# A change to a kernel

A Trainium2 kernel in Tile. Each change is traced through the code before it is run; then its result is given, and at the end why.

## The inputs

From the reference program:

~~~python
kernel_name = 'mk_perceiver_d2_seqx_r4_8e91da'
~~~

The reference program's inputs, by name, type and shape:

~~~text
x: float32 [32, 64, 256]
ctx_1024: float32 [32, 1601, 256]
mask_BxS2_ik0: int32 [32, 1601]
L0_xattn_wq: float32 [256, 256]
L0_xattn_bq: float32 [256]
L0_xattn_wk: float32 [256, 256]
L0_xattn_bk: float32 [256]
L0_xattn_wv: float32 [256, 256]
L0_xattn_bv: float32 [256]
L0_xattn_wo: float32 [256, 256]
L0_xattn_bo: float32 [256]
L0_attn_basis_q: float32 [32, 256]
L0_attn_phase_q: float32 [256, 32]
L0_attn_amp_q: float32 [256, 32]
L0_attn_basis_k: float32 [32, 256]
L0_attn_phase_k: float32 [256, 32]
L0_attn_amp_k: float32 [256, 32]
L0_attn_basis_v: float32 [32, 256]
L0_attn_phase_v: float32 [256, 32]
L0_attn_amp_v: float32 [256, 32]
L0_attn_basis_o: float32 [32, 256]
L0_attn_phase_o: float32 [256, 32]
L0_attn_amp_o: float32 [256, 32]
L0_ffn_Wg: float32 [256, 1]
L0_ffn_Wq: float32 [256, 256]
L0_ffn_Wk: float32 [256, 256]
L0_ffn_Wv: float32 [256, 256]
L0_ffn_Wo: float32 [256, 256]
L1_xattn_q_w: float32 [256, 256]
L1_xattn_q_b: float32 [256]
L1_xattn_k_w: float32 [256, 256]
L1_xattn_k_b: float32 [256]
L1_xattn_v_w: float32 [256, 256]
L1_xattn_v_b: float32 [256]
L1_attn_ln_gamma: float32 [256]
L1_attn_ln_beta: float32 [256]
L1_attn_w_qkv: float32 [256, 3072]
L1_attn_w_out: float32 [1024, 256]
L1_attn_log_temp: float32 [1]
L1_ffn_Wq: float32 [256, 512]
L1_ffn_bq: float32 [512]
L1_ffn_bn_gamma: float32 [64]
L1_ffn_bn_beta: float32 [64]
L1_ffn_sub_key0: float32 [32, 32]
L1_ffn_sub_key1: float32 [32, 32]
L1_ffn_expert_down: float32 [256, 256]
L1_ffn_expert_up: float32 [256, 256]
~~~

## The kernel

This version passes the check below. Parts that the changes do not touch are left out, as marked.

~~~python
# ... lines 1 to 4 stand in the diff
from concourse import bass_isa, mybir
from concourse._compat import with_exitstack
from concourse.masks import make_identity
F32 = mybir.dt.float32
F32R = mybir.dt.float32r
BF16 = mybir.dt.bfloat16
I32 = mybir.dt.int32
AF = mybir.ActivationFunctionType
# ... lines 13 to 15 left out
DRAM = bass.MemoryType.DRAM
P = 128
NB, NQ, D = 32, 64, 256
NT = NB * NQ // P
NTOK = NB * NQ
NG = NB // 4
NK = 1601
NCH = (NK + P - 1) // P
NKP = NCH * P
NKE = 1608
# ... lines 26 to 35 stand in the diff
NEG = -1.0e30
def drain(steps):
    while True:
        try:
# ... lines 40 to 42 left out
class Kernel:
    def __init__(self, ctx, tc, ins, out):
        self.tc, self.nc, self.ins, self.out = tc, tc.nc, ins, out
        self.flip = 0
        nc = self.nc
        self.const = ctx.enter_context(tc.tile_pool(name="const", bufs=1))
# ... lines 49 to 51 left out
        self.identb = self.const.tile([P, P], BF16, tag="identb", name="identb")
        nc.vector.tensor_copy(self.identb, self.ident)
        self.mhalf = self.const.tile([P, 16], F32, tag="mhalf", name="mhalf")
        nc.gpsimd.memset(self.mhalf, -0.5)
        self.sc = ctx.enter_context(tc.tile_pool(name="sa1_sc", bufs=1))
        keep = ctx.enter_context(tc.tile_pool(name="keep", bufs=1, space=DRAM))
# ... lines 58 to 61 left out
    def evac(self, dst, src):
        self.flip ^= 1
        if self.flip:
            self.nc.scalar.copy(dst, src)
# ... lines 66 to 71 left out
        with self.nc.allow_non_contiguous_dma(reason="a bias, once"):
# ... lines 73 to 82 left out
    def load_weight_T(self, pool, ps, name):
        raw = pool.tile([P, 2, D], F32, tag="wraw", name=f"raw_{name}", bufs=2)
# ... lines 85 to 87 left out
            tp = ps.tile([P, 512], F32, tag="mm", name=f"tp_{name}_{ic}")
# ... lines 89 to 94 left out
    def inv_sqrt(self, pool, var, eps, name):
        nc = self.nc
        shape = list(var.shape)
# ... lines 98 to 116 left out
    def layernorm_T(self, pool, ps, dst, name):
        nc = self.nc
        mv, rstd = self.norm_stats(pool, self.X, name)
        for g in range(4):
            xn = pool.tile([P, 4, D], F32, tag="ln_xn", name=f"{name}_xn{g}", bufs=2)
            for i in range(4):
                t = 4 * g + i
                nc.vector.tensor_scalar(
                    xn[:, i, :], self.X[:, t, :], mv[:, t, 0:1], rstd[:, t : t + 1],
                    ALU.subtract, ALU.mult,
                )
            for cc in range(2):
                tp = ps.tile([P, 512], F32, tag="mm", name=f"{name}_tp{g}_{cc}")
# ... lines 130 to 134 left out
    def project(self, ps, w, xT, col, n, name):
        t = ps.tile([P, 512], F32, tag="mm", name=name)
        for cc in range(2):
            self.nc.tensor.matmul(
                t[:, :n], w[:, cc, col : col + P], xT[:, cc, :], start=(cc == 0), stop=(cc == 1)
            )
        return t
    def power(self, pool, v, name):
        nc = self.nc
        shape = list(v.shape)
        y = pool.tile(shape, F32, tag="rq_y", name=f"{name}_y")
        t = pool.tile(shape, F32, tag="rq_t", name=f"{name}_t")
        nc.gpsimd.tensor_tensor(y, v, self.mhalf[:, : shape[1]], ALU.pow)
        nc.gpsimd.tensor_tensor(t, y, y, ALU.mult)
        nc.gpsimd.tensor_tensor(t, t, v, ALU.mult)
        nc.gpsimd.tensor_scalar(t, t, -0.5, 1.5, ALU.mult, ALU.add)
        nc.gpsimd.tensor_tensor(y, y, t, ALU.mult)
        return y
    def rsqrt(self, pool, var, eps, name):
# ... lines 154 to 165 stand in the diff
        shape = list(ph.shape)
        c1 = 6.28125
        c2 = float.fromhex("0x1.fb5p-10")
        c3 = 2.0 * math.pi - c1 - c2
        n = pool.tile(shape, F32, tag=tags[0], name=f"{name}_n")
        r = pool.tile(shape, F32, tag=tags[1], name=f"{name}_r")
        nc.vector.tensor_scalar(n, ph, 1.0 / (2.0 * math.pi), MAGIC, ALU.mult, ALU.add)
        nc.vector.tensor_scalar(n, n, MAGIC, None, ALU.subtract)
# ... lines 174 to 179 left out
    WNAMES = (
# ... lines 181 to 183 left out
    def load_x(self, t, n):
        xin = self.ins["x"].rearrange("b q d -> (b q) d").rearrange("(t p) d -> p t d", p=P)
        self.nc.sync.dma_start(self.X[:, t : t + n, :], xin[:, t : t + n, :])
    def biases(self, wp, n, which):
        b = self.WNAMES[n][3]
        got = []
        for x in which:
# ... lines 191 to 196 stand in the diff
    def stream_setup(self, wp, bg, bank):
# ... lines 198 to 211 stand in the diff
            self.load_natural(ph[:, :, sl], ins[f"L0_attn_phase_{x}"])
            self.load_natural(am[:, :, sl], ins[f"L0_attn_amp_{x}"])
            nc.sync.dma_start(bas[sl], ins[f"L0_attn_basis_{x}"])
            yield
        self.wff = [self.load_weight(wp, f"L0_ffn_W{x}") for x in "qkvo"]
        self.wg = self.load_cols(wp, ins["L0_ffn_Wg"].rearrange("n o -> (n o)"), 2, "wg")
        self.own = wp.tile([P, 4], F32, tag="own", name="own")
# ... lines 219 to 223 left out
        self.blk = wp.tile([P, P], F32, tag="blk", name="blk")
        nc.gpsimd.memset(self.blk, 0.0)
        for h in (slice(0, 64), slice(64, P)):
            nc.gpsimd.memset(self.blk[h, h], 1.0)
        self.blkb = wp.tile([P, P], BF16, tag="blkb", name="blkb")
        nc.vector.tensor_copy(self.blkb, self.blk)
        yield
        self.eye = wp.tile([P, NQ], BF16, tag="eye", name="eye")
        nc.vector.tensor_tensor(self.eye, self.ident[:, :64], self.ident[:, 64:], ALU.add)
        tri = bg.tile([P, P], F32, tag="oT", name="tri")
# ... lines 234 to 238 left out
        self.tri = wp.tile([P, NQ], BF16, tag="tri", name="tri64")
        for h in (slice(0, 64), slice(64, P)):
# ... lines 241 to 250 left out
        tp = bank("set_wt")
# ... lines 252 to 255 left out
        tp = bank("set_wo")
# ... lines 257 to 263 left out
        tp = bank("set_bt")
# ... lines 265 to 313 left out
            t = bg.tile([P, D], F32, tag="sp", name=f"sa1_{x}_t")
# ... lines 315 to 331 left out
    def weight_max(self, bg, which, got):
        nc = self.nc
        for i, (src, _) in enumerate(self.weight_pieces(which)):
            shape = [P] + list(src.shape)[1:]
            w = bg.tile(shape, F32, tag="sp", name=f"{which}_a{i}")
# ... lines 337 to 344 left out
    def weight_grid(self, which, got, bank):
        part = self.part_max(self.sc, got, f"{which}_am")
# ... lines 347 to 352 left out
    def weight_round(self, bg, which):
        nc = self.nc
        for i, (src, dst) in enumerate(self.weight_pieces(which)):
            shape = [P] + list(src.shape)[1:]
            w = bg.tile(shape, F32, tag="sp", name=f"{which}_b{i}")
# ... lines 358 to 369 left out
    def twice_normed(self, small, bg, t):
        nc = self.nc
        h = bg.tile([P, D], F32, tag="sp", name=f"sa1_h{t}")
        for i, src in enumerate((self.X[:, t, :], h)):
# ... lines 374 to 381 left out
            nc.vector.tensor_scalar(h, src, mv[:, 0, 0:1], rstd, ALU.subtract, ALU.mult)
# ... lines 383 to 394 left out
    def stream(self):
        nc, tc, ins = self.nc, self.tc, self.ins
        with ExitStack() as ctx:
            def pool(tag, bufs=1, **kw):
                return ctx.enter_context(tc.tile_pool(name=f"st_{tag}", bufs=bufs, **kw))
            wp = pool("wp")
            dram = pool("dram", space=DRAM)
            inp = pool("in", 2)
            kq = pool("kq")
            kp_ = pool("kst")
            vp_ = pool("v")
            pt = pool("pt", 3)
            small = pool("s", 4)
            work = pool("w", 2)
            bg = pool("bg", 1)
            dkv = pool("dk", 4, space=DRAM)
            dq = pool("dq", 2, space=DRAM)
            ps_t = pool("pst", 2, space=PSUM)
            ps_m = pool("psm", 5, space=PSUM)
            ps_a = pool("psa", 1, space=PSUM)
            ctx.enter_context(tc.manual_schedule())
            self.rows = dram.tile([NB, NKP], BF16, tag="rows", name="rows")
            self.wscale = {}
            acc = ps_a.tile([P, 8, NQ], F32, tag="acc", name="acc")
# ... lines 419 to 426 stand in the diff
                return ps_m.tile([P, 512], F32, tag="mm", name=name)
            def normed(g, name):
                x = self.X[:, 2 * g : 2 * g + 2, :]
                st = small.tile([P, 2, 6], F32, tag="st", name=f"{name}_st{g}")
# ... lines 431 to 438 left out
                for t in range(2):
                    nc.vector.tensor_scalar(
                        xn[:, t, :], x[:, t, :], mv[:, t, 0:1], rstd[:, t : t + 1],
                        ALU.subtract, ALU.mult,
                    )
                yield
                tp = bank(f"{name}_xt{g}")
# ... lines 446 to 451 left out
                xT = bg.tile([P, 2, 2 * P], F32, tag="xT", name=f"{name}_xT{g}")
                nc.scalar.copy(xT, tp.rearrange("p (c n) -> p c n", c=2))
                yield
                return xT
# ... lines 456 to 465 left out
            def queries(n, g):
                name = f"xa{n}"
                if g == 0 and n == 1:
                    self.load_natural(self.wq, ins[self.WNAMES[n][0]])
                xT = yield from normed(g, name)
                qp = project(None, self.wq, xT, f"{name}_qp{g}")
# ... lines 472 to 480 left out
                nc.gpsimd.tensor_tensor(qf, qf, qs[:, 0], ALU.subtract)
                yield
                nc.vector.tensor_copy(qs[:, 1], qf)
                nc.gpsimd.tensor_tensor(qs[:, 2], qf, qs[:, 1], ALU.subtract)
# ... lines 485 to 487 left out
                qd = dq.tile([3, D, 2 * P], BF16, tag="qd", name=f"{name}_qd{g}")
                nc.sync.dma_start(qd.rearrange("s (c p) n -> p s c n", p=P), qs)
                waiting[0] = True
# ... lines 491 to 508 stand in the diff
                        tp[:, 4 * q4 : 4 * q4 + 4, :].rearrange("p h d -> p (h d)"),
                        raw[:, 2 * q4 : 2 * q4 + 2, :].rearrange("p b q -> p (b q)"), self.ident,
# ... lines 511 to 533 stand in the diff
            def finish(n, t):
                name = f"xa{n}_{t}"
                raw = bg.tile([P, 8, NQ], F32, tag="fraw", name=f"{name}_raw")
                nc.scalar.copy(raw, acc)
                yield
                yield
                o = yield from heads_out(raw, name, raw[:, :4])
                nc.vector.tensor_tensor(o, o, self.bv[n], ALU.add)
# ... lines 542 to 546 left out
                oT = yield from flipped(o, name, raw[:, 4:])
                ao = bank(f"{name}_ao")
                for c in range(2):
                    nc.tensor.matmul(
                        ao[:, :D], oT[:, c, :], self.wo[:, c, :], start=(c == 0), stop=(c == 1)
                    )
                nc.vector.tensor_tensor(o, ao[:, :D], self.bo, ALU.add)
                nc.vector.tensor_tensor(x, x, o, ALU.add)
                yield
            def attention(g, name, qT, kT, mask, out):
# ... lines 557 to 569 left out
                for t in range(2):
# ... lines 571 to 573 left out
                    for s in range(2):
                        sp = bank(f"{name}_s{g}_{t}_{s}").rearrange(
# ... lines 576 to 593 left out
                        sp = sp.rearrange("p c h k -> p (c h) k")
                        mx = small.tile([P, 8], F32, tag="mx8", name=f"{name}_mx{g}_{t}_{s}")
                        nc.vector.tensor_reduce(mx, sp, AX.X, ALU.max)
                        nc.vector.tensor_tensor(
                            e[:, s], sp, mx.unsqueeze(2).to_broadcast([P, 8, NQ]), ALU.subtract
# ... lines 599 to 603 left out
                    for s in range(2):
                        tp = bank(f"{name}_tp{g}_{t}_{s}").rearrange("p (a n) -> p a n", n=P)
# ... lines 606 to 611 left out
                        nc.scalar.copy(pT[:, 4 * s : 4 * s + 4, :], tp)
                        yield
                    av = bank(f"{name}_av{g}_{t}").rearrange("p (s q) -> p s q", q=NQ)
                    for b in range(2):
                        for q4 in range(4):
                            for hh in range(4):
                                j = hh % 2
                                r = slice(64 * j, 64 * j + 64)
                                pp = 4 * (q4 % 2 ^ b) + 2 * (q4 // 2) + hh // 2
                                nc.tensor.matmul(
                                    av[32 * hh : 32 * hh + 32, 2 * q4 + b, :],
                                    self.v2[r, 2 * t + b, (4 * q4 + hh) // 2, :],
                                    pT[r, pp, 64 * b : 64 * b + 64], start=True, stop=True,
                                )
# ... lines 626 to 633 stand in the diff
                nc_ = len(w)
                for b in range(4):
                    for j in range(2):
                        for cc in range(nc_):
                            nc.tensor.matmul(
                                vp[64 * j : 64 * j + 64, b, :],
                                xT[cc][:, b * NQ : (b + 1) * NQ],
# ... lines 641 to 643 left out
                nc.scalar.copy(
                    self.v2[:, :, :, :16], vp.rearrange("p b (a d) -> p b a d", d=16)
                )
            def self0(g):
                xT = yield from normed(g, "sa0")
                rp = bank(f"sa0_rp{g}")
                for cc in range(2):
                    nc.tensor.matmul(
                        rp[: 3 * NH, : 2 * P], self.basT[:, cc, : 3 * NH], xT[:, cc, :],
                        start=(cc == 0), stop=(cc == 1),
                    )
                rT = bg.tile([3 * NH, 2 * P], F32, tag="oT", name=f"sa0_rT{g}")
                nc.scalar.copy(rT, rp[: 3 * NH, : 2 * P])
                yield
                qp = bank(f"sa0_qp{g}").rearrange("p (c n) -> p c n", c=2)
                for c in range(2):
                    nc.tensor.matmul(
                        qp[:, c, :], self.wT[:NH, c * P : (c + 1) * P], rT[:NH],
# ... lines 662 to 677 left out
                def out(t, oT):
                    rp = bank(f"sa0_ro{g}_{t}")
# ... lines 680 to 693 left out
            def ffn0(g):
                xT = yield from normed(g, "ff0")
# ... lines 696 to 702 left out
                def two(tag):
# ... lines 704 to 788 left out
            def load(i, raw=None):
                if raw is None:
                    raw = inp.tile([P, 2, KG], F32, tag="raw", name=f"raw{i}", bufs=3)
# ... lines 792 to 799 left out
            def split(i):
                raw, n = raws.pop(i), 2 * width(i)
                hi = inp.tile([P, 2, KG], F32R, tag="chi", name=f"chi{i}", bufs=3)
                lo = inp.tile([P, 2, KG], F32R, tag="clo", name=f"clo{i}", bufs=3)
# ... lines 804 to 808 left out
            kds, vs, ksts, cuts, loads, due = {}, {}, {}, [], [], []
# ... lines 810 to 819 left out
            def tick(b=-1):
                if b < 0:
                    due[:], rest = loads[:], due[:]
                    del loads[:]
                    for one in rest:
                        one()
                left = 2
                for one in list(cuts):
                    work = one[1] == "work"
                    if one[0] > b and work:
                        if left == 0:
                            continue
                        left -= 1
                    while True:
                        one[1] = next(one[2], None)
                        if one[1] is None:
                            cuts.remove(one)
                        if one[1] is None or one[0] > b:
# ... lines 838 to 840 left out
            def parted(i, x, quick):
# ... lines 842 to 846 left out
                nc.scalar.copy(ks[:, 0, :, :m], x)
                eng.tensor_tensor(x, x, ks[:, 0, :, :m], ALU.subtract)
                eng.tensor_tensor(ks[:, 2, :, :m], x, upper(x), ALU.subtract)
                if not quick:
                    yield "wait"
                    yield "work"
                nc.scalar.copy(ks[:, 1, :, :m], upper(x))
# ... lines 854 to 860 stand in the diff
                p, tag, k = (inp, "raw", 3) if n else (bg, ("kz", "kT")[x - 1], 1)
                raw = p.tile([P, 2, D], F32, tag=tag, name=f"wraw{n}_{x}", bufs=k)
# ... lines 863 to 869 stand in the diff
                parts = {0: split(0)}
                wk, wv = cut(wraw.pop(), 0, 1), None
                turn = len(seq) // 2
                def keys(i):
                    m = 2 * width(i)
                    hi, lo = parts[i]
# ... lines 876 to 882 stand in the diff
                    for oc in range(2):
                        j = 0
                        for w, x in ((0, hi), (1, hi), (0, lo)):
                            for cc in range(2):
# ... lines 887 to 891 left out
                    for oc in range(2):
                        nc.vector.tensor_scalar(
                            r[:, oc, :m], kp[:, oc, :m], self.bk[n][:, oc : oc + 1], None,
# ... lines 895 to 897 left out
                    cuts.append([seq[i][0][0], next(steps), steps, i])
                    return 12 * m
                def values(i):
                    hi, lo = parts.pop(i)
# ... lines 902 to 905 left out
                    for j, (b, c) in enumerate(seq[i]):
                        vs[b, c] = v[:, j]
                    vp = bank(f"vp{i}").rearrange("p (i d) -> p i d", i=2)
                    for i1 in range(2):
                        o = slice(i1 * w_, (i1 + 1) * w_)
                        j = 0
                        for cc in range(2):
                            for x, w in ((hi, 0), (hi, 1), (lo, 0)):
# ... lines 914 to 918 left out
                    nc.scalar.copy(
# ... lines 920 to 922 left out
                def fetched(i):
                    if i < len(seq) and i not in raws and i not in parts:
                        raws[i] = None
                        loads.append(lambda: loaded(i))
                def loaded(i):
                    through(NEVER, i - 1 if i == turn + 2 else i - 3)
                    raws[i] = load(i)
                def through(b, i):
                    for one in [x for x in cuts if x[0] == b and x[3] <= i]:
                        for _ in one[2]:
                            pass
                        cuts.remove(one)
                def second(x):
# ... lines 936 to 941 stand in the diff
                parts[1] = split(1)
                two = []
                for i in range(len(seq)):
                    through(NEVER, i)
                    for b in range(2 * NB):
                        through(b, i - 3)
                    yield keys(i)
                    if i + 2 < len(seq):
                        cuts.append([NEVER, "work", halved(i + 2), i + 2])
                    if i == 0:
                        wv = cut(wraw.pop(), 0, 2)
                    if i == turn - 2:
                        loads.append(lambda: second(1))
                    elif i == turn - 1:
                        wk = cut(two[0], 1, 1)
                        loads.append(lambda: second(2))
                        fetched(i + 3)
                    elif i == turn:
                        wv = cut(two[1], 1, 2)
                        fetched(i + 3)
                        fetched(i + 4)
                    elif i < 2 or i > 5:
# ... lines 964 to 966 left out
            def fetch(u):
                b, q4 = divmod(u, 4)
                while keyed.get(b, 0) < NCH:
                    made[0] += next(proj)
# ... lines 971 to 993 stand in the diff
                ksts[u] = k
            def tokens(u):
                b, q4 = divmod(u, 4)
                return qsts[b // 4], 4 * q4, slice((b % 4) * NQ, (b % 4 + 1) * NQ)
            def maxima(u):
                q, h0, tok = tokens(u)
                k = ksts[u]
                mx = small.tile([P, 2, 4], F32, tag="mx", name=f"mx{u}")
                for g, (k0, n) in enumerate(NATGROUPS):
                    sp = [bank(f"sp{u}_{a}_{g}") for a in range(2)]
                    for a in range(2):
                        r = slice(64 * a, 64 * a + 64)
# ... lines 1006 to 1012 stand in the diff
                            mx[:, a, g : g + 1], sp[a][:, :n], AX.X, ALU.max
                        )
                    if g < 3:
                        yield
                neg = small.tile([P, 2], F32, tag="neg", name=f"neg{u}")
                nc.vector.tensor_reduce(neg, mx, AX.X, ALU.max, negate=True)
                mm = small.tile([P, 2, 2], BF16, tag="mm", name=f"mm{u}")
# ... lines 1020 to 1035 stand in the diff
                k = ksts[u]
                two = min(2, NCH - 2 * i)
                m = min(P, NK - 2 * i * P)
                sp = ps_t.tile([P, 2, 4, NQ], F32, tag="tp", name=f"tp{u}_{i}")
                for c in range(two):
# ... lines 1041 to 1047 stand in the diff
                nc.scalar.activation(e[:m, :two], sp[:m, :two], AF.Exp)
                return e
            def weighted(u, i, e):
                b, q4 = divmod(u, 4)
                slot = 2 * q4 + b % 2
                for c in range(2 * i, min(2 * i + 2, NCH)):
                    m = min(P, NK - c * P)
                    for h in range(4):
                        nc.tensor.matmul(
                            acc[32 * h : 32 * h + 17, slot, :], vs[b, c][:m, 4 * q4 + h, :],
                            e[:m, c - 2 * i, h, :], start=(c == 0), stop=(c == NCH - 1),
                        )
            NU = 2 * NB * 4
            proj = projections()
            made = [0]
            def keys_values(target, slack=0.0):
                while made[0] < target * PER_BATCH and (
                    banks[0] < 2 or made[0] < (target - slack) * PER_BATCH
                ):
                    got = next(proj, None)
                    if got is None:
                        return
                    made[0] += got
            ends, spare, groups, current = [], [], [], []
            def prepare():
                for which, n in (("L1_attn_w_qkv", 24), ("L1_attn_w_out", 8)):
                    got = self.sc.tile([P, n], F32, tag=f"wm{n}", name=f"{which}_m")
                    yield from self.weight_max(bg, which, got)
                    yield from self.weight_grid(which, got, bank)
                    yield from self.weight_round(bg, which)
                yield from self.temperature()
            def end_step():
                for queue in (ends, spare):
                    while queue:
                        n, t, steps = queue[0]
                        if next(steps, True) is None:
                            return
                        queue.pop(0)
                        if n == 1:
                            spare.append((2, t, self.twice_normed(small, bg, t)))
                        elif n == 0 and t % 2 == 1:
                            g = t // 2
                            groups.append((128 + 16 * g - 2, self0(g)))
                            groups.append((128 + 16 * g - 1, ffn0(g)))
            def group_step():
                while current or groups:
                    if not current:
                        groups.sort(key=lambda x: x[0])
                        current.append(groups.pop(0)[1])
                    if next(current[0], True) is None:
                        return
                    current.pop()
            raws = {0: load(0)}
            wraw = [weight(0, 1)]
            self.bk = self.biases(wp, 0, "k")
            raws[1] = load(1)
            wraw.insert(0, weight(0, 2))
            self.load_x(0, 2)
# ... lines 1106 to 1122 stand in the diff
                raws[2 + i] = load(
                    2 + i,
                    early[:, i * 2 * KG : (i + 1) * 2 * KG].rearrange("p (c n) -> p c n", c=2),
                )
            pad = bg.tile([NB, NKP - NK], BF16, tag="e", name="pad")
            nc.vector.memset(pad, 0.0)
            nc.sync.dma_start(self.rows[:, NK:], pad)
            steps = queries(0, 0)
            def banks_made(n):
                for _ in range(n):
                    made[0] += next(proj)
                    tick()
            banks_made(1)
            for _ in range(2):
# ... lines 1137 to 1141 left out
            assert waiting[0]
# ... lines 1143 to 1149 left out
            for i, _ in enumerate(maxima(0)):
                if i < 4:
                    banks_made(1)
            groups.append((15, self.stream_setup(wp, bg, bank)))
            late = []
            for u in range(NU):
# ... lines 1156 to 1161 stand in the diff
                    groups.append((u + 15, queries(*divmod((u + 15) // 16, NG))))
                if u + 2 < NU and u + 2 not in ksts:
                    fetch(u + 2)
                nat = maxima(u + 1) if u + 1 < NU else iter(())
                for i, js in enumerate(((0, 1, 2), (3, 4), (5, 6))):
                    for _ in range((2, 2, 0)[i]):
                        next(nat, None)
                    for done in late:
                        weighted(*done)
                        if done[1] == 6 and done[0] % 8 == 7:
                            n, t = divmod(done[0] // 8, NT)
                            ends.append((n, t, finish(n, t)))
                            next(ends[-1][2])
# ... lines 1175 to 1195 left out
    def part_max(self, pool, cols, name):
        part = pool.tile([P, 1], F32, tag="am_part", name=f"{name}_part")
        self.nc.vector.tensor_reduce(part, cols, AX.X, ALU.max)
        return part
    def spread_max(self, pool, part, name, bank):
        got = pool.tile([P, 1], F32, tag=name, name=name)
        tp = bank(f"{name}_all")[:, :P]
        self.nc.tensor.matmul(tp, part.to_broadcast([P, P]), self.ident, start=True, stop=True)
# ... lines 1204 to 1234 left out
    def exact_exp(self, pool, x, name):
# ... lines 1236 to 1240 left out
        hi = 0.693359375
# ... lines 1242 to 1255 left out
    def l1_self(self, one, qk):
        nc, tc, sc = self.nc, self.tc, self.sc
        temp = self.temp
        with ExitStack() as ctx:
            keep = ctx.enter_context(tc.tile_pool(name="sa1_keep", bufs=1))
            small = ctx.enter_context(tc.tile_pool(name="sa1_small", bufs=2))
# ... lines 1262 to 1274 left out
            def two(name, tags=(0, 1, 2, 3)):
# ... lines 1276 to 1416 left out
            rows = rz.rearrange("p t j a -> p t (j a)")
# ... lines 1418 to 1592 left out
    NE, NKEY, PAD = 256, 32, 36
    SENT, HIT = -1.0e30, 1.0e30
    PRODUCTS = {1: 4, 7: 5, 10: 6, 11: 7}
    def pk_setup(self, one, psum):
        nc, ins, NKEY = self.nc, self.ins, self.NKEY
        def tile(name, shape):
            return one.tile(shape, F32, tag=name, name=f"pk_{name}")
# ... lines 1600 to 1607 left out
        raw = tile("raw", [P, 2, D])
# ... lines 1609 to 1642 left out
        tp = psum("pk_kt")
# ... lines 1644 to 1646 left out
        tp = psum("pk_dt")
# ... lines 1648 to 1662 left out
    def pk_front(self, ctx, qk, add, two):
        nc, tc = self.nc, self.tc
        small = ctx.enter_context(tc.tile_pool(name="pk_fs", bufs=2))
        work = ctx.enter_context(tc.tile_pool(name="pk_fw", bufs=2))
# ... lines 1667 to 1680 left out
        def normed(t, n, got=None):
# ... lines 1682 to 1693 left out
            for i in range(n):
                nc.scalar.activation(
                    xn[:, i, :], self.X[:, t + i, :], AF.Identity,
                    bias=off[:, i : i + 1], scale=rstd[:, i : i + 1],
                )
            return xn
        def flipped(t, n, xn):
            tp = banks(f"pk_xt{t}")
            for cc in range(2):
                for i in range(n):
                    nc.tensor.transpose(
                        tp[:, cc, i * P : (i + 1) * P], xn[:, i, cc * P : (cc + 1) * P],
                        self.ident,
                    )
            nc.scalar.copy(hT[:, :, t * P : (t + n) * P], tp[:, :, : n * P])
# ... lines 1709 to 1738 left out
        for g in range(4):
# ... lines 1740 to 1749 left out
            if g == 0:
                add(12, 4)
                got = stats(12, 4)
# ... lines 1753 to 1756 left out
        def one(name):
            return small.tile([P, 1], F32, tag=name, name=f"pk_{name}")
# ... lines 1759 to 1783 left out
    def l1_ffn(self, hT, qT, G):
        nc, tc = self.nc, self.tc
        NE, NKEY, PAD, SENT, HIT = self.NE, self.NKEY, self.PAD, self.SENT, self.HIT
        with ExitStack() as ctx:
            big = ctx.enter_context(tc.tile_pool(name="pk_big", bufs=1))
            small = ctx.enter_context(tc.tile_pool(name="pk_small", bufs=2))
            work = ctx.enter_context(tc.tile_pool(name="pk_w", bufs=2))
# ... lines 1791 to 1796 left out
            def bank(name, tag):
                return psum.tile([P, 512], F32, tag=tag, name=name, bufs=1 + (tag in "bce"))
# ... lines 1799 to 1830 left out
            def scores(t):
                sp = bank(f"pk_sp{t}", "b")
# ... lines 1833 to 1837 left out
                raw = work.tile([P, 16, NKEY], F32, tag="sraw", name=f"pk_sraw{t}")
# ... lines 1839 to 1932 left out
            raws, nps, ws, prs, wps, aTs, ops = {}, {}, {}, {}, {}, {}, {}
# ... lines 1934 to 1996 left out
    def run(self):
        self.stream()
        with self.tc.tile_pool(name="pk_one", bufs=1) as one, self.tc.manual_schedule():
# ... lines 2000 to 2004 left out
def kernel(**inputs):
# ... lines 2006 to 2009 left out
    arrays, ins = {}, {}
    for name, value in inputs.items():
# ... lines 2012 to 2014 left out
        elif name in ("L1_xattn_q_w", "L1_xattn_k_w", "L1_xattn_v_w"):
# ... lines 2016 to 2018 left out
        ins[name] = nc.dram_tensor(
# ... lines 2020 to 2026 left out
~~~

## The check

Each version is built for the chip and then run in the instruction-level simulator with its race detector on. The run must end, and the outputs must be finite and agree with the reference within bounds. A version can fail by a data race, a semaphore race, a deadlock, NaN or inf, wrong values, a read of memory that it has not written, or a refusal by the build. The simulator fills memory that was never written with NaN and refuses most reads of bytes that still belong to an earlier tile. Tile gives a tile its slot at its first write; tiles of one tag take their slots in the order in which the code first writes them, while other ready work may be reordered; a deadlock over slots is found when the kernel is built. The race detector takes semaphore waits and drains, with what follows from them, as order. Queue order serves between TensorE's matmuls and transposes, except in the row-tile case below; on another engine it does not order a compute instruction's write after an earlier compute instruction's read, whatever the distance. It also counts as data races, when nothing orders them, two engines on one PSUM bank and 32-partition quadrant, reads included; two matmuls from different row tiles of one tiling mode into one bank and quadrant; and two Pool instructions in which different Q7 cores both read or both write the same 16 partitions, the cores being counted from each operand's start partition. A wait on an engine's compute instruction covers its earlier compute instructions. Most reads of SBUF or PSUM bytes last written under another tensor's name are refused, padding included.

## Change 1, to the kernel above

~~~diff
--- before.py
+++ after.py
@@ -1,4 +1,5 @@
 import math
+from itertools import product
 from contextlib import ExitStack
 import concourse.bass as bass
 import concourse.tile as tile
@@ -26,10 +27,8 @@
 KG = 2 * P
 MLAST = NKE - (NCH - 1) * P
 NATGROUPS = [(0, 401), (401, 400), (801, 400), (1201, 400)]
-ROWS = [slice(r + a, r + b, c) for r in (0, 64) for a, b, c in ((0, 32, 2), (1, 32, 2), (35, 51, 1))]
-MAXR, MASKR = slice(96, 98), slice(34, 99, 64)
-PARTS = ((0, 0), (0, 2), (1, 1), (0, 0), (2, 0), (1, 1))
-QPARTS = ((0, 2), (1, 0), (0, 1), (2, 0), (0, 1), (1, 0))
+FIRST, SECOND, THIRD = slice(0, 32, 2), slice(1, 32, 2), slice(33, 64, 2)
+MAXR, MASKR, ZERO = 32, 36, 40
 NH = 32
 INNER = 1024
 MAGIC = 12582912.0
@@ -154,12 +153,25 @@
         v = pool.tile(list(var.shape), F32, tag="rq_v", name=f"{name}_v")
         self.nc.gpsimd.tensor_scalar(v, var, eps, None, ALU.add)
         return self.power(pool, v, name)
-    def split_fp32r(self, pool, src, name, tag):
+    def split_fp32r(self, pool, src, name, tag, keys):
         nc = self.nc
-        hi = pool.tile(list(src.shape), F32R, tag=f"{tag}_hi", name=f"{name}_hi")
-        lo = pool.tile(list(src.shape), F32R, tag=f"{tag}_lo", name=f"{name}_lo")
-        nc.vector.tensor_copy(hi, src)
-        nc.vector.tensor_tensor(lo, src, hi.bitcast(F32), ALU.subtract)
+        hi = pool.tile([P, 2, D], F32R, tag=f"{tag}_hi", name=f"{name}_hi")
+        lo = pool.tile([P, 2, D], F32R, tag=f"{tag}_lo", name=f"{name}_lo")
+        views = [(src, hi, lo)]
+        if keys:
+            views = [
+                (
+                    src.rearrange("p c (q j a d) -> p a (c q) d j", j=2, a=2, d=16)[:, a],
+                    *(
+                        x.rearrange("p c (q d a j) -> p a (c q) d j", a=2, j=2, d=16)[:, a]
+                        for x in (hi, lo)
+                    ),
+                )
+                for a in range(2)
+            ]
+        for src, h, l in views:
+            nc.vector.tensor_copy(h, src)
+            nc.vector.tensor_tensor(l, src, h.bitcast(F32), ALU.subtract)
         return hi, lo
     def cosine(self, pool, dst, ph, name, tags):
         nc = self.nc
@@ -191,6 +203,17 @@
             full = self.ins[b % x if n else b + x]
             if x == "v":
                 got.append(self.load_row(wp, full, D, f"b{x}{n}"))
+            elif x == "k":
+                t = wp.tile([P, 2], F32, tag=f"bk{n}", name=f"bk{n}")
+                with self.nc.allow_non_contiguous_dma(reason="a bias, once"):
+                    for q, a, j in product(range(2), repeat=3):
+                        (self.nc.sync if n else self.nc.scalar).dma_start(
+                            t[64 * q + 2 * a + j : 64 * q + 64 : 4],
+                            full.rearrange("(c q j a d) -> q j a d c", q=2, j=2, a=2, d=16)[
+                                q, j, a
+                            ],
+                        )
+                got.append(t)
             else:
                 got.append(self.load_cols(wp, full, 2, f"b{x}{n}"))
         return got
@@ -198,14 +221,14 @@
         nc, ins = self.nc, self.ins
         self.wo = self.load_weight(wp, "L0_xattn_wo")
         self.bo = self.load_row(wp, ins["L0_xattn_bo"], D, "bo0")
-        for n, x in ((0, "v"), (1, "q"), (1, "k"), (1, "v")):
+        for n, x in ((0, "v"), (1, "q"), (1, "k")):
             dict(q=self.bq, k=self.bk, v=self.bv)[x].extend(self.biases(wp, n, x))
         yield
         self.wT = wp.tile([P, D], F32, tag="wT", name="wT")
         self.woT = wp.tile([NH, D], F32, tag="woT", name="woT")
         self.basT = wp.tile([P, 2, P], F32, tag="basT", name="basT")
         ph = bg.tile([P, 2, 4 * NH], F32, tag="kz", name="ph")
-        am = bg.tile([P, 2, 4 * NH], F32, tag="o", name="am")
+        am = bg.tile([P, 2, 4 * NH], F32, tag="xT", name="am")
         bas = bg.tile([P, D], F32, tag="kT", name="bas")
         for i, x in enumerate("qkvo"):
             sl = slice(i * NH, (i + 1) * NH)
@@ -419,8 +442,10 @@
             nc.vector.memset(acc, 0.0)
             def layer(b):
                 return b // NB
-            def parity(x):
-                return x.rearrange("p (j a) n -> a p j n", a=2)
+            def parity(x, a):
+                return x.rearrange("p (j a) n -> a p j n", a=2)[a]
+            def halves(x):
+                return x.rearrange("(r p) h n -> r p h n", r=2)
             banks = [0]
             def bank(name):
                 banks[0] += 1
@@ -491,18 +516,22 @@
                 yield
                 yield
                 q = qring[g % 2]
-                for x, (r, two) in enumerate(zip(ROWS, QPARTS)):
-                    for a, part in enumerate(two):
+                qh = halves(q)
+                for a in range(2):
+                    for r, rows, part in (
+                        (a, FIRST, 0), (1 - a, FIRST, 2), (a, SECOND, 1), (1 - a, SECOND, 0),
+                        (a, THIRD, 0), (1 - a, THIRD, 1),
+                    ):
                         nc.sync.dma_start(
-                            parity(q[r])[a],
+                            parity(qh[r, rows], a),
                             qd[part].rearrange("(j a d) n -> a d j n", a=2, d=16)[a],
                         )
-                    if x % 2:
-                        yield
-                nc.sync.dma_start(q[MAXR], q[51:53])
+                        if r != a:
+                            yield
+                nc.sync.dma_start(q[MAXR : P : 64], q[ZERO : P : 64])
                 qsts[NG * n + g] = q
                 yield
-            def heads_out(raw, name, o=None):
+            def heads_out(raw, name, o):
                 tp = bank(f"{name}_ot").rearrange("p (h d) -> p h d", d=32)
                 for q4 in range(4):
                     nc.tensor.transpose(
@@ -511,23 +540,17 @@
                     )
                 rs = small.tile([P, 16], F32, tag="rs", name=f"{name}_rc")
                 nc.vector.reciprocal(rs, tp[:, :, 16])
-                if o is None:
-                    o = bg.tile([P, 16, 16], F32, tag="o", name=f"{name}_o")
-                else:
-                    o = o.rearrange("p a (h d) -> p (a h) d", d=16)
+                o = o.rearrange("p a (h d) -> p (a h) d", d=16)
                 nc.vector.tensor_tensor(
                     o, tp[:, :, :16], rs.unsqueeze(2).to_broadcast([P, 16, 16]), ALU.mult
                 )
                 yield
                 return o.rearrange("p h d -> p (h d)")
-            def flipped(o, name, oT=None):
+            def flipped(o, name, oT):
                 tp = bank(f"{name}_oT").rearrange("p (c n) -> p c n", n=P)
                 for c in range(2):
                     nc.tensor.transpose(tp[:, c, :], o[:, c * P : (c + 1) * P], self.ident)
-                if oT is None:
-                    oT = bg.tile([P, 2, P], F32, tag="oT", name=f"{name}_oTs")
-                else:
-                    oT = oT.rearrange("p (c a) n -> p c (a n)", c=2)
+                oT = oT.rearrange("p (c a) n -> p c (a n)", c=2)
                 nc.scalar.copy(oT, tp[:, :2, :])
                 yield
                 return oT
@@ -626,8 +649,8 @@
                     raw = bg.tile([P, 8, NQ], F32, tag="kz", name=f"{name}_raw{g}_{t}")
                     nc.scalar.copy(raw, av)
                     yield
-                    o = yield from heads_out(raw, f"{name}_{g}_{t}")
-                    oT = yield from flipped(o, f"{name}_{g}_{t}")
+                    o = yield from heads_out(raw, f"{name}_{g}_{t}", raw[:, :4])
+                    oT = yield from flipped(o, f"{name}_{g}_{t}", raw[:, 4:])
                     yield from out(t, oT)
             def values(g, name, xT, w, cols):
                 vp = bank(f"{name}_v{g}").rearrange("p (b n) -> p b n", n=P)
@@ -854,7 +877,9 @@
                 yield "store"
                 for b, k0, n, o in spans(i):
                     nc.sync.dma_start(
-                        kds[b][:, :, k0 : k0 + n].rearrange("s (c p) n -> p s c n", p=P),
+                        kds[b].rearrange("s (c q) (h n) -> (q h) s c n", c=2, h=4)[
+                            :, :, :, k0 : k0 + n
+                        ],
                         ks[:, :, :, o : o + n],
                     )
             def weight(n, x):
@@ -863,7 +888,7 @@
                 self.load_natural(raw, ins[self.WNAMES[n][x]])
                 return raw
             def cut(raw, n, x):
-                return self.split_fp32r(wp, raw, f"w{n}_{x}", f"w{x}")
+                return self.split_fp32r(wp, raw, f"w{n}_{x}", f"w{x}", x == 1)
             keyed = {}
             NEVER = 2 * NB
             def projections():
@@ -876,7 +901,7 @@
                     n = layer(seq[i][0][0])
                     for b, _ in seq[i]:
                         if b not in kds:
-                            kds[b] = dkv.tile([3, D, NKP], BF16, tag="kd", name=f"kd{b}")
+                            kds[b] = dkv.tile([3, 4 * 16, 4 * NKP], BF16, tag="kd", name=f"kd{b}")
                         keyed[b] = keyed.get(b, 0) + 1
                     r = work.tile([P, 2, KG], F32, tag="kr", name=f"kr{i}", bufs=3)
                     kp = bank(f"kp{i}").rearrange("p (c n) -> p c n", c=2)
@@ -936,6 +961,11 @@
                     through(NEVER, turn - 2 + x)
                     two.append(weight(1, x))
                 def halved(i):
+                    if raws[i] is None:
+                        left = due + loads
+                        del due[:], loads[:]
+                        for one in left:
+                            one()
                     parts[i] = split(i)
                     return
                     yield
@@ -971,23 +1001,24 @@
                 tick(b)
                 k = kring[u % 3]
                 if u == 2:
-                    for r in (slice(32, 35), slice(51, 64), slice(96, 99), slice(115, P)):
-                        nc.sync.dma_start(k[r], kring[0][r])
-                for r, two in zip(ROWS, PARTS):
-                    rows = [
-                        kds[b][part, 64 * q4 : 64 * q4 + 64, :NKE] for part in two
-                    ]
-                    if two[0] == two[1]:
-                        nc.sync.dma_start(k[r], rows[0].rearrange("(h d) n -> d h n", d=16))
-                        continue
-                    for a, x in enumerate(rows):
+                    for r in (32, 96):
+                        nc.sync.dma_start(k[r : r + 32 : 4], kring[0][r : r + 32 : 4])
+                kh = halves(k).rearrange("r p (a j) n -> r a p (j n)", a=2)
+                d = kds[b][:, 16 * q4 : 16 * q4 + 16]
+                for rows, part in ((FIRST, 0), (THIRD, 1)):
+                    for r in range(2):
                         nc.sync.dma_start(
-                            parity(k[r])[a],
-                            x.rearrange("(j a d) n -> a d j n", a=2, d=16)[a],
+                            halves(k)[r, rows].rearrange("p h n -> p (h n)"), d[part]
+                        )
+                for a in range(2):
+                    for r in range(2):
+                        nc.sync.dma_start(
+                            kh[r, a, SECOND],
+                            d[0 if r == a else 2, :, 2 * a * NKP : 2 * a * NKP + 2 * NKP],
                         )
                 if layer(b) == 1:
                     nc.sync.dma_start(
-                        k[MASKR],
+                        k[MASKR : P : 64, :, :NKE],
                         self.rows[b % NB, :NKE].unsqueeze(0).unsqueeze(0)
                         .to_broadcast([2, 4, NKE]),
                     )
@@ -1006,7 +1037,7 @@
                         for j in range(2):
                             nc.tensor.matmul(
                                 sp[a][64 * j : 64 * j + 64, :n], q[r, h0 + 2 * j + a, tok],
-                                k[r, 2 * j + a, k0 : k0 + n], start=True, stop=True,
+                                k[r, 2 * a + j, k0 : k0 + n], start=True, stop=True,
                             )
                     for a in range(2):
                         nc.vector.tensor_reduce(
@@ -1020,16 +1051,19 @@
                 nc.vector.tensor_copy(mm[:, :, 0], neg)
                 nc.vector.tensor_tensor(mm[:, :, 1], neg, mm[:, :, 0], ALU.subtract)
                 yield
-                rp = ps_t.tile([P, 512], F32, tag="tp", name=f"rp{u}")
+                rp = bank(f"rp{u}")
                 for a in range(2):
-                    nc.tensor.matmul(
-                        rp[MAXR, a * P : (a + 1) * P], mm[:, a, :], self.identb,
-                        start=True, stop=True,
-                    )
-                nc.scalar.copy(
-                    parity(q[MAXR, h0 : h0 + 4, tok]).rearrange("a p j n -> p a j n"),
-                    rp[MAXR, : 2 * P].rearrange("p (a j n) -> p a j n", a=2, n=NQ),
-                )
+                    for x in range(2):
+                        r = MAXR + 64 * x
+                        nc.tensor.matmul(
+                            rp[r : r + 1, a * P : (a + 1) * P], mm[:, a, x : x + 1],
+                            self.identb, start=True, stop=True,
+                        )
+                for r in (slice(MAXR, MAXR + 1), slice(MAXR + 64, MAXR + 65)):
+                    nc.scalar.copy(
+                        q[r, h0 : h0 + 4, tok].rearrange("p (j a) n -> p a j n", a=2),
+                        rp[r, : 2 * P].rearrange("p (a j n) -> p a j n", a=2, n=NQ),
+                    )
                 yield
             def probabilities(u, i):
                 q, h0, tok = tokens(u)
@@ -1041,7 +1075,7 @@
                     k0 = (2 * i + c) * P
                     for h in range(4):
                         nc.tensor.matmul(
-                            sp[:m, c, h, :], k[:, h, k0 : k0 + m], q[:, h0 + h, tok],
+                            sp[:m, c, h, :], k[:, 2 * (h % 2) + h // 2, k0 : k0 + m], q[:, h0 + h, tok],
                             start=True, stop=True,
                         )
                 e = pt.tile([P, 2, 4, NQ], F32, tag="e", name=f"e{u}_{i}")
@@ -1106,17 +1140,18 @@
             self.wq = wp.tile([P, 2, D], F32, tag="wq", name="wq")
             self.load_natural(self.wq, ins[self.WNAMES[0][0]])
             self.bq, self.bv = self.biases(wp, 0, "q"), []
-            kring = [kp_.tile([P, 4, NKE], BF16, tag=f"kst{r}", name=f"kst{r}") for r in range(3)]
+            kring = [kp_.tile([P, 4, NKP], BF16, tag=f"kst{r}", name=f"kst{r}") for r in range(3)]
             qring = [kq.tile([P, 16, 2 * P], BF16, tag=f"qst{r}", name=f"qst{r}") for r in range(2)]
             for k in kring[:2]:
                 nc.gpsimd.memset(k, 0.0)
-                nc.gpsimd.memset(k[MAXR], 1.0)
+                for r in (MAXR, MAXR + 64):
+                    nc.gpsimd.memset(k[r : r + 1], 1.0)
             for q in qring:
                 nc.gpsimd.memset(q, 0.0)
                 for a in range(2):
+                    r = 64 * a + 32
                     nc.gpsimd.memset(
-                        q[32 + 64 * a : 35 + 64 * a].rearrange("p (j a) n -> p j a n", a=2)[:, :, a],
-                        1.0,
+                        q[r : r + 5].rearrange("p (j a) n -> p j a n", a=2)[:, :, a], 1.0
                     )
             early = kring[2].rearrange("p h n -> p (h n)").bitcast(F32)
             for i in range(6):
@@ -1156,6 +1191,13 @@
                 b, q4 = divmod(u, 4)
                 if u in (2, 3, 4):
                     self.load_x(1 << (u - 1), 1 << (u - 1))
+                if u == 133:
+                    assert not ends
+                    nc.sync.dma_start(
+                        self.bo,
+                        ins[self.WNAMES[1][3] % "v"].unsqueeze(0).to_broadcast([P, D]),
+                    )
+                    self.bv.append(self.bo)
                 if u in (8, 132):
                     spare.append((2, 0, prepare() if u == 8 else self.affine_grids(bg)))
                 if u % 16 == 1 and u + 15 < NU:
~~~

### Trace

1. Hunks in order.
   - Constants: rows become FIRST 0,2..30, SECOND 1,3..31, THIRD 33,35..63. MAXR is 32, MASKR 36, ZERO 40.
   - `split_fp32r`: key weight columns are permuted through views.
   - `biases`: the k bias is loaded by eight DMAs.
   - `stream_setup`: `bv` of layer 1 is dropped, and `am` moves to tag xT.
   - `parity`/`halves` views; q stores by half.
   - `heads_out`/`flipped` always reuse `raw`; tag o goes.
   - Store into `kds` and its shape `[3, 64, 4*NKP]`.
   - `halved` flushes pending loads.
   - `fetch`: new k loads, and the u == 2 copy.
   - `maxima`: `rp` moves to `bank`, with one-row matmuls and two copies.
   - `probabilities`: k head index.
   - Start-up: `kring` is NKP wide, with new memsets.
   - u == 133: `self.bo` is reloaded.

2. Are the permuted key columns consistent? The source order inside 128 columns is (q j a d) and the destination is (q d a j), so the output partition is 64q + 4d + 2a + j. The bias uses `t[64 * q + 2 * a + j : 64 * q + 64 : 4]`, which is 16 rows over d with the same offset. The store `"s (c q) (h n) -> (q h) s c n"` has 64 rows (c q) = 32c + q if q is 32 long and c=2. The combined destination partition is q*4 + h, so q = 16*(p//64) + d and h = 2a + j. Row 32c + 16*(p//64) + d then belongs to q4 = 2c + p//64, which matches `d = kds[b][:, 16 * q4 : 16 * q4 + 16]`. This closes.

3. Head order: k index 2a + j holds head 2j + a. `maxima` reads q head `h0 + 2*j + a` against k `2 * a + j`. `probabilities` reads `2 * (h % 2) + h // 2`, which for h=1 gives 2 (a=1, j=0) and for h=2 gives 1 (a=0, j=1). Both agree.

4. Parts by row: for parity a, q half a has FIRST part 0, SECOND 1, THIRD 0; the other half has FIRST 2, SECOND 0, THIRD 1. In k, FIRST is 0, THIRD is 1, and SECOND is 0 where r == a, else 2. The products are 0·0, 1·0, 0·1, 2·0, 0·2, 1·1: six distinct terms, as before.

5. Max rows: `rp[r : r + 1, ...]` has r = 32 and 96, legal starting quadrants, in column tiles 32 and 96 of one row tile. The two ScalarE copies follow and read the same rows. q[32] is zeroed from row 40 before `maxima`. Both halves carry k = 1 at 32 and 96, and the hi and lo maxima are summed only over the full 128 rows. This is sound.

6. The ones in q: `q[r : r + 5]` for parity a covers rows 32 to 36 of half a. Rows 33 and 35 are overwritten by THIRD, row 32 by the zero copy, and row 36 is the mask. Row 34 stays 1.0, so k row 34 (and 98) must be zero. `kring[0]` and `kring[1]` are memset to 0.0.

7. What writes row 34 of `kring[2]`? That tile is first used as `early`, whose six slots of 512 span 3072 fp32 = 6144 bf16 out of 4·1664 = 6656. At u == 2 the copy is `k[r : r + 32 : 4]`, rows 32,36,..60 and 96,100,..124. The loads write 0..31 and the odd rows 33..63. Even rows 34,38,..62 and 98..126 are written by neither. The old code copied 32:35 and 51:64, and ROWS filled 35:51, so every row was covered. `for k in kring[:2]` leaves out the third ring.

8. Consequence at unit 2: `k[r, 2 * a + j, k0 : k0 + n]` takes all 64 rows. Row 34 holds bf16 halves of fp32 data, and q there is 1.0 for that parity. The low halves have near-random exponent fields, so NaN patterns are likely. In index 3, flat column 6144 is column 1152, and columns 1152 to 1600 of those rows were never written. Group (801, 400) reads up to 1200 and so meets unwritten bytes. No printed line closes this; lines 1137 to 1141 and 1143 to 1149 are left out, but the old version needed no clearing there.

9. Is there an earlier unwritten read? The `kds` source of FIRST and THIRD is `d[part]`, full width 4·1664. The old read stopped at `:NKE` = 1608, and MLAST = 1608 − 1536 = 72 indicates that the last chunk is stored 72 wide. `spans` is left out, but by that constant, columns 1608..1663 of each head are never written in DRAM. `halves(k)[r, rows]` copies them at `fetch(0)`. SECOND does likewise with `2 * a * NKP + 2 * NKP`. Matmuls stop at 1601, so those columns are harmless to the values, yet the DMA itself reads unwritten memory.

10. Remaining places.
    - Space: `kring` grows 3·4·56·2 = 1344 bytes, tag o and `bv` give back about 2 KiB.
    - `am` in xT: groups run one at a time through `current`, so no second holder stands in the way.
    - `heads_out` writes `raw[:, :4]` after the transposes have read it into PSUM; the transposes are awaited by the reciprocal.
    - `flipped` writes `raw[:, 4:]`, also already consumed.
    - `halved` runs pending loads before `split`, so `raws[i]` is filled.
    - u == 133: the last layer-0 finish starts soon after unit 127, and its few yields fit in the units before 133. The lines that call `end_step` are left out.

11. Weighing: the uncleared even rows of `kring[2]` are certain on any schedule, giving a read of stale and partly never-written rows at unit 2. The padded `kds` read probably comes even earlier, at the first fetch. Both are reads of memory the kernel never wrote. If the simulator lets the DMA of padding through, stale raw bit patterns could surface as NaN first. The forecast is failure by an unwritten read, with NaN as the nearest alternative.

Verdict before the run: it reads memory that it has not written, or goes out of bounds (chance of passing: 8 in 100).

### Result

The version produced NaN or inf.

~~~text
NonfiniteError: kd0_225 has 3584 nan elements, 3.3653846153846154%
~~~

## Trying a fix

Step 9 found it: `kd0` is NKP wide, and 3584 is 16 rows × 4 heads × 56 columns, 1608 to 1663, or 3.365% of the 16 × 6656 elements of `d[part]`. An NKE pitch keeps rows whole; a step of 2 also copies the even rows of steps 7 and 8.

~~~diff
--- before.py
+++ after.py
@@ -902,5 +902,5 @@
                     for b, _ in seq[i]:
                         if b not in kds:
-                            kds[b] = dkv.tile([3, 4 * 16, 4 * NKP], BF16, tag="kd", name=f"kd{b}")
+                            kds[b] = dkv.tile([3, 4 * 16, 4 * NKE], BF16, tag="kd", name=f"kd{b}")
                         keyed[b] = keyed.get(b, 0) + 1
                     r = work.tile([P, 2, KG], F32, tag="kr", name=f"kr{i}", bufs=3)
@@ -1003,5 +1003,5 @@
                 if u == 2:
                     for r in (32, 96):
-                        nc.sync.dma_start(k[r : r + 32 : 4], kring[0][r : r + 32 : 4])
+                        nc.sync.dma_start(k[r : r + 32 : 2], kring[0][r : r + 32 : 2])
                 kh = halves(k).rearrange("r p (a j) n -> r a p (j n)", a=2)
                 d = kds[b][:, 16 * q4 : 16 * q4 + 16]
@@ -1015,5 +1015,5 @@
                         nc.sync.dma_start(
                             kh[r, a, SECOND],
-                            d[0 if r == a else 2, :, 2 * a * NKP : 2 * a * NKP + 2 * NKP],
+                            d[0 if r == a else 2, :, 2 * a * NKE : 2 * a * NKE + 2 * NKE],
                         )
                 if layer(b) == 1:
@@ -1141,5 +1141,5 @@
             self.load_natural(self.wq, ins[self.WNAMES[0][0]])
             self.bq, self.bv = self.biases(wp, 0, "q"), []
-            kring = [kp_.tile([P, 4, NKP], BF16, tag=f"kst{r}", name=f"kst{r}") for r in range(3)]
+            kring = [kp_.tile([P, 4, NKE], BF16, tag=f"kst{r}", name=f"kst{r}") for r in range(3)]
             qring = [kq.tile([P, 16, 2 * P], BF16, tag=f"qst{r}", name=f"qst{r}") for r in range(2)]
             for k in kring[:2]:
~~~

The stores evidently end at column 1608, so every element of the narrower `kds` is written before it is read. `early` needs 6144 of 6432 bf16 elements, and each ring tile shrinks by 448 bytes per partition. Odd-row loads and the even-row copy now cover rows 32 to 63 and 96 to 127 of `kring[2]`. The permutation and the six part products recount correctly; a left-out use of the old pitch or a hidden race around `self.bo` remains possible. Chance of passing: 84 in 100.

The patched version passed the check.

The run confirms that the two edits together pass; the patched version was not run on a chip. The step of 2 was not tested alone, so that hunk is supported by the code only. The patch cures the fault: the copies stay whole rows, now of stored columns. It gives up the NKP width of `kring` and `kds`. That the stores end at 1608 is read from the count, since `spans` is left out.

## Why change 1 failed

The deciding rule comes from the section on the check and from the message: the simulator fills unwritten memory with NaN, and a DMA that reads it stops the run. The earlier kernel read `:NKE` of each row and so never touched the padding.

The second fault, which no run showed by itself, falls partly under the same rule: past what `early` filled, the even rows of `kring[2]` were never written. What `early` did fill lies in the same tile, so the rule on an earlier tile's bytes does not refuse it. It is still the wrong data: a row that a matmul takes needs its intended value where the other operand is not zero, and a finite one where it is zero.

On a chip this padding is harmless: `maxima` and `probabilities` stop at column 1601, so the garbage columns reach no matmul. The rows 34 and 98 of `kring[2]` are a separate fault, which would put wrong values on a chip (not run).

The trace in hindsight. The forecast of failure was right, and step 9 decided it. Its width rested on the left-out `spans` and on MLAST = 72; the message settles that. Step 11 left open whether the checker objects to the copy itself; it does, and reports NaN, the kind that the forecast had put second to an unwritten read. Steps 6 to 8 found a second fault in the even rows of `kring[2]`. The run stopped before it; the patched version does not have it, since its copy steps by 2. The doubt over `end_step` in step 10 rests on left-out lines.

To carry over. When a layout change turns per-row reads that stopped at the stored width into whole padded rows, count the columns between the stored and the padded width and find their writer. When row slices change, list every row of each ring buffer and who first writes it.
